# A change to a kernel

A Trainium2 kernel in raw Bass. Each change is traced through the code before it is run; then its result is given, and at the end why.

## The inputs

From the reference program:

~~~python
kernel_name = 'mk_sandwich_d4_jaxref_r8_8b810b'
~~~

The reference program's inputs, by name, type and shape:

~~~text
L0_attn_x: float32 [8, 256, 128]
L0_attn_W_in: float32 [128, 416]
L0_attn_conv_k: float32 [4, 1, 160]
L0_attn_theta: float32 [1, 1, 32, 4, 8]
L0_attn_decay_slopes: float32 [28]
L0_attn_anchor_slopes: float32 [4]
L0_attn_score_scale: float32 [32]
L0_attn_W_re: float32 [4, 4]
L0_attn_W_im: float32 [4, 4]
L0_attn_norm_scale: float32 [8]
L0_attn_W_out: float32 [128, 128]
L0_ffn_w1: float32 [8, 512, 128]
L0_ffn_w2: float32 [8, 128, 256]
L0_ffn_router_w: float32 [8, 128]
L1_attn_Wqkv: float32 [384, 128]
L1_attn_bqkv: float32 [384]
L1_attn_Wout: float32 [128, 128]
L1_attn_bout: float32 [128]
L1_ffn_Wr: float32 [8, 128]
L1_ffn_W1: float32 [8, 128, 512]
L1_ffn_b1: float32 [8, 512]
L1_ffn_W2: float32 [8, 512, 128]
L1_ffn_b2: float32 [8, 128]
L2_attn_W_attn: float32 [128, 384]
L2_attn_W_proj: float32 [128, 128]
L2_ffn_ln1_weight: float32 [128]
L2_ffn_ln1_bias: float32 [128]
L2_ffn_ln2_weight: float32 [128]
L2_ffn_ln2_bias: float32 [128]
L2_ffn_qkv_weight: float32 [192, 128]
L2_ffn_proj_weight: float32 [128, 128]
L2_ffn_router_weight: float32 [128, 8]
L2_ffn_moe_w1: float32 [8, 128, 256]
L2_ffn_moe_w2: float32 [8, 256, 128]
L3_attn_Wc_down: float32 [128, 64]
L3_attn_Wq_up: float32 [64, 128]
L3_attn_Wkv_up: float32 [64, 16]
L3_attn_Wc_proj: float32 [128, 128]
L3_ffn_w_gate: float32 [16, 128]
L3_ffn_w1_e: float32 [16, 64, 128]
L3_ffn_w3_e: float32 [16, 64, 128]
L3_ffn_w2_e: float32 [16, 128, 64]
L3_ffn_w1_s: float32 [128, 128]
L3_ffn_w3_s: float32 [128, 128]
L3_ffn_w2_s: float32 [128, 128]
~~~

## The kernel

This version passes the check below. Parts that the changes do not touch are left out, as marked.

~~~python
from contextlib import ExitStack
import numpy as np
import concourse.bass as bass
from concourse import mybir
ALU = mybir.AluOpType
ACT = mybir.ActivationFunctionType
AX = mybir.AxisListType
F32 = mybir.dt.float32
BF16 = mybir.dt.bfloat16
POOL_GROUPS = 3
P = 128
NB, L = 8, 256
# ... lines 13 to 15 left out
(L0_ATTN, L0_FFN, L1_ATTN, L1_FFN, L2_ATTN, L2_FFN, L3_ATTN, L3_FFN) = range(8)
# ... lines 17 to 21 left out
QH = KQ * HC
CHUNKS = 4
HALF_M = NM // 2
# ... lines 25 to 27 left out
NH, HD = 16, 8
SM_SCALE = 1.0 / float(np.sqrt(np.float32(HD)))
PARTS = 7 * HD
AUG = 3
# ... lines 32 to 36 left out
E8, F8 = 8, 256
# ... lines 38 to 41 left out
NG = 4
# ... lines 43 to 65 left out
def block_program(nc, x, packs, packs_bf, out):
    ctx = ExitStack()
    with ctx:
# ... lines 69 to 77 left out
        X = sb("X", [P, NB * T, D])
# ... lines 79 to 104 left out
        QS, KS = sb("QS", [P, T * NH, SLOT], BF16), sb("KS", [P, T * NH, SLOT], BF16)
        QT, KT = sb("QT", [P, NH // 2, L], BF16), sb("KT", [P, NH // 2, L], BF16)
# ... lines 107 to 131 left out
        def there(u):
            return 0 <= u < NB
# ... lines 134 to 143 left out
        lg, ex = sb("lg", [P, T, E16]), sb("ex", [P, T, E16])
        gmx, gsm = sb("gmx", [P, T]), sb("gsm", [P, T])
# ... lines 146 to 164 left out
        PSB = PS[:].bitcast(BF16)
# ... lines 166 to 170 left out
        GATES = {l: PS[:, b, o:o + T * E16].rearrange("p (t e) -> p t e", t=T)
# ... lines 172 to 180 left out
        a_w, a_soft, a_z, a_q, a_lg, a_p, a_red, a_trig, a_pp, a_cum, a_pr, a_sum, a_arg, a_sil, a_ty, a_yT = (
            sem("a_" + n) for n in "w soft z q lg p red trig pp cum pr sum arg sil ty yT".split())
        AT = {l: {n: sem(f"t{l}_{n}") for n in (own + " qkv tr m st pt pv ot otr o oT oTs").split()}
              for l, own in ((L1_ATTN, "ld ks qs kq va s mx mtr mev"), (L2_ATTN, "ld ks qs kq va pn"),
                             (L3_ATTN, "ld ks qs kq va s mx mtr mev lat lats"))}
        FF = {l: {n: sem(f"f{l}_{n}") for n in ("gate ge gx g y o oc " + own).split()}
              for l, own in ((L0_FFN, "hn sg"), (L1_FFN, ""), (L2_FFN, "c rk"), (L3_FFN, "hn sg cn c cT"))}
        m_ld, m_kp, m_vp = sem("m_ld"), sem("m_kp"), sem("m_vp")
        m_xst, m_xrs, m_st, m_rs, m_n1, m_tr, m_n1T, m_qkv, m_sc, m_ex, m_ao, m_aT, m_aTs, m_y = (
            sem("m_" + n) for n in "xst xrs st rs n1 tr n1T qkv sc ex ao aT aTs y".split())
        run = RUN
        order = {l: n for n, l in enumerate(run)}
# ... lines 193 to 198 left out
        tail0, k = {}, 0
# ... lines 200 to 206 left out
        COPIES = {L1_ATTN: 4, L2_ATTN: 4, L3_ATTN: 3}
        LOADS = {L1_ATTN: 2, L2_ATTN: 2, L3_ATTN: 1}
        KEY_HEADS = {L1_ATTN: NH, L2_ATTN: NH, L3_ATTN: 1}
# ... lines 210 to 222 left out
        def split_keys(engine, l):
            nk = KEY_HEADS[l]
            kn = slice(0, T * NH, NH) if nk == 1 else slice(0, T * NH)
            cur, dst = kf[:, 0:T * nk], KS[:].rearrange("p n (s d) -> p n s d", d=HD)[:, kn]
# ... lines 227 to 238 left out
            engine.sem_inc(AT[l]["ks"], 1)
        def split_queries(engine, l, par):
            dst = QSs[par].rearrange("p n (s d) -> p n s d", d=HD)
# ... lines 242 to 248 left out
            engine.tensor_tensor(dst[:, :, 2:6:3, :], spread(qf[:], 2), spread(dst[:, :, 1, :], 2), ALU.subtract)
            engine.drain()
            engine.sem_inc(AT[l]["qs"], 1)
        def own_head(l):
            n = order[l]
            return n == 0 or run[n - 1] == L2_FFN
        hTs = (hT, hN[:])
        shares_of = (cw, cwn)
        LAST_CHUNKS = 5
# ... lines 258 to 263 stand in the diff
        def key_products(engine, u, n):
            t, g, ns = n // NG, n % NG, u + 1
# ... lines 266 to 268 left out
        def value_products(engine, u, n):
            t, g, ns = n // NG, n % NG, u + 1
            return engine.tensor_tensor(prod[:, n, 0:4 * HD * ns].rearrange("p (q d s) -> p q d s", q=4, s=ns),
                                        short(ex2, u)[:, 4 * n:4 * n + 4, :].unsqueeze(2).to_broadcast([P, 4, HD, ns]),
                                        VC[:, t, g, :, 0:ns].unsqueeze(1).to_broadcast([P, 4, HD, ns]), ALU.mult)
# ... lines 274 to 296 left out
        def _(pool):
# ... lines 298 to 304 left out
            def tail_rstd(count):
                rstd(tl_stat, tl_rstd, count, tmv, tve, trs)
# ... lines 307 to 314 left out
            for l in run:
# ... lines 316 to 326 left out
                if l in (L1_ATTN, L3_ATTN):
# ... lines 328 to 335 left out
                    def one(i, par):
                        if within(i, 1):
                            values_for(i + 1, 1 - par)
                        if within(i, 2):
                            head_rstd(i + (head0[l] + 4))
                            pool.wait_ge(a["ld"], (i + 3) * LOADS[l])
                            pool.wait_ge(a["tr"], (i + 2) * COPIES[l])
# ... lines 343 to 353 left out
                if l == L2_ATTN:
# ... lines 355 to 362 left out
                    def one(i, par):
                        if within(i, 1):
                            pool.wait_ge(a["ld"], (i + 2) * LOADS[l])
                            pool.wait_ge(a["tr"], (i + 1) * COPIES[l])
# ... lines 367 to 372 left out
                        if within(i, -1):
                            tail_rstd(i + tail0[l])
# ... lines 375 to 379 left out
                if l == L1_FFN:
                    behind = AT[L2_ATTN]
# ... lines 382 to 391 stand in the diff
                            split_keys(pool, L2_ATTN)
                        if i == NB - 1:
                            split_queries(pool, L2_ATTN, 0)
                    continue
                if l == L2_FFN:
                    def inner_rstd(u):
                        rstd(m_st, m_rs, u + 1, nmv, nve, nrs)
                    mine = range(T * NG - POOL_GROUPS, T * NG)
# ... lines 400 to 445 left out
                if l in FF:
                    head_rstd(head0[l] + 2)
                    if l == L0_FFN:
                        pool.wait_ge(x_done, 1 + tail0[l])
# ... lines 450 to 483 left out
        def _(act):
# ... lines 485 to 492 left out
            for l in run:
# ... lines 494 to 544 left out
                elif l in (L1_ATTN, L3_ATTN):
                    a = AT[l]
                    width, ntr, half = (2 * L if l == L1_ATTN else 384), COPIES[l], NH // 4
# ... lines 548 to 550 left out
                    def parts_copy(u, n, dst, bank=7):
                        act.wait_ge(a["tr"], u * ntr + (n + 1))
                        act.activation(dst, PSB[:, bank, 0:dst.shape[1] * L].rearrange("p (a b) -> p a b", b=L),
                                       ACT.Copy).then_inc(a["kq"], 1)
# ... lines 555 to 570 left out
                    def one(i, par):
                        A, M, B, D = within(i, 0), within(i, 1), within(i, 2), within(i, -1)
                        lo, hi = slice(0, half), slice(half, 2 * half)
# ... lines 574 to 606 left out
                elif l == L2_ATTN:
                    a, half = AT[l], NH // 4
                    lo, hi = slice(0, half), slice(half, 2 * half)
                    def parts_copy(u, n, dst, bank=7):
                        act.wait_ge(a["tr"], u * 4 + (n + 1))
                        act.activation(dst, PSB[:, bank, :].rearrange("p (a b) -> p a b", b=L),
                                       ACT.Copy).then_inc(a["kq"], 1)
# ... lines 614 to 629 left out
                    def one(i, par):
                        A, B, D = within(i, 0), within(i, 1), within(i, -1)
                        for p in range(NH // 2):
# ... lines 633 to 638 left out
                            if p == 3 and B:
                                parts_copy(i + 1, 0, KTs[1 - par][:, lo])
                            if p == 4 and D:
                                outputs_copy(i - 1)
                            if p == 4 and B:
                                parts_copy(i + 1, 1, KTs[1 - par][:, hi])
                            if p == 5 and B:
                                parts_copy(i + 1, 2, QTs[1 - par][:, lo])
# ... lines 647 to 653 stand in the diff
                    act.wait_ge(w_in["l2f"], 16)
                    def inner_copy(u):
# ... lines 656 to 658 left out
                    def short_exp(u):
                        act.wait_ge(m_sc, u + 1)
                        act.activation(short(ex2, u), short(sc2, u), ACT.Exp).then_inc(m_ex, 1)
# ... lines 662 to 664 left out
                    def gate_exp(u):
                        act.wait_ge(f["ge"], u + 1)
                        act.activation(ex[:, :, 0:E8], lg[:, :, 0:E8], ACT.Exp).then_inc(f["gx"], 1)
# ... lines 668 to 694 left out
                    gate_exp(0)
                    short_copy(1)
                    warm(ACT.Gelu_apprx_tanh)
# ... lines 698 to 712 stand in the diff
                elif l == L3_FFN:
                    f = FF[l]
                    def gate_exp(u):
                        act.wait_ge(f["ge"], u + 1)
                        act.activation(ex[:], lg[:], ACT.Exp, scale=-1.0).then_inc(f["gx"], 1)
# ... lines 718 to 732 left out
                    def result_copy(u):
                        act.wait_ge(f["o"], u * LAST_CHUNKS + (LAST_CHUNKS + 2))
                        if u:
                            act.wait_ge(x_done, u + (tail0[l] + 1))
                        act.activation(acc[:], Y, ACT.Copy).then_inc(f["oc"], 1)
# ... lines 738 to 740 left out
                    for i in range(NB):
                        for c in range(LAST_CHUNKS):
# ... lines 743 to 749 left out
                            if c == 4 and there(i + 2):
                                gate_exp(i + 2)
                    result_copy(NB - 1)
                elif l == L1_FFN:
                    f = FF[l]
# ... lines 755 to 761 stand in the diff
                    def hidden(u):
                        act.wait_ge(f["g"], u + 1)
# ... lines 764 to 767 left out
                                                 PS[:, 2 * (u % 2) + j // 2, (j % 2) * L:(j % 2 + 1) * L], ACT.Gelu,
                                                 bias=w("l1f", "b1")[:, j:j + 1])
# ... lines 770 to 781 stand in the diff
                        act.wait_ge(f["ge"], u + 1)
                        act.activation(ex[:, :, 0:E8], lg[:, :, 0:E8], ACT.Exp).then_inc(f["gx"], 1)
                    gate_exp(0)
# ... lines 785 to 796 left out
        def _(pe):
            ident = w("const", "ident")
            identb = w("cbf", "ident")
            def head_transpose(l, i):
                pe.wait_ge(hd_h, i + (head0[l] + 2))
                for t in range(T):
                    ins = pe.transpose(TR[:, t * P:(t + 1) * P], h[:, t, :], ident)
                ins.then_inc(hd_tr, 1)
            pe.wait_ge(w_in["const"], 16)
            pe.sem_inc(x_done, 1)
            for l in run:
                if own_head(l):
# ... lines 809 to 812 left out
                        ins = pe.transpose(TR[:, t * P:(t + 1) * P], h[:, t, :], ident)
# ... lines 814 to 822 stand in the diff
                def y_free(i):
                    pe.wait_ge(x_done, i + (tail0[l] + 1))
                if l == L0_ATTN:
# ... lines 826 to 845 left out
                    def cumulate(u, c):
# ... lines 847 to 850 left out
                        for g in range(2):
                            dst = PS[:, 2 + 2 * (c % 2) + g, :]
# ... lines 853 to 908 left out
                elif l in (L1_ATTN, L3_ATTN):
# ... lines 910 to 912 left out
                    ntr, half, rows = COPIES[l], NH // 4, PARTS + AUG
# ... lines 914 to 1228 left out
                elif l == L2_FFN:
                    f, GATE = FF[l], GATES[l]
# ... lines 1231 to 1233 left out
                    pe.sem_inc(f["oc"], 2)
# ... lines 1235 to 1260 left out
                    def router(u):
                        pe.wait_ge(hd_hT, u + (head0[l] + 2))
                        if u == 1:
                            pe.wait_ge(f["oc"], 3)
                        for t in range(T):
                            ins = pe.matmul(GATE[:, t, 0:E8], hTs[u % 2][:, t * P:(t + 1) * P], w("l2f", "router"),
                                            start=True, stop=True)
                        ins.then_inc(f["gate"], 1)
# ... lines 1269 to 1275 left out
                    def up(u, c):
                        pe.wait_ge(f["y"], u * E8 + (c + 1))
                        for b in range(2):
                            ins = pe.matmul(PS[:, 2 * (c % 2), b * L:(b + 1) * L],
                                            w("l2f", "w1")[:, (2 * c + b) * P:(2 * c + b + 1) * P], hTs[u % 2],
                                            start=True, stop=True)
                        ins.then_inc(f["g"], 1)
                    def down(u, c):
                        pe.wait_ge(f["y"], u * E8 + (c + 3))
                        pe.wait_ge(f["oc"], u * E8 + (c + 1))
                        for t in range(T):
                            for b in range(2):
                                ins = pe.matmul(PS[:, 4 + c % 2, t * P:(t + 1) * P],
                                                y[:, c % 2, b * L + t * P:b * L + (t + 1) * P],
                                                w("l2f", "w2")[:, (2 * c + b) * D:(2 * c + b + 1) * D],
                                                start=b == 0, stop=b == 1)
                        ins.then_inc(f["o"], 1)
# ... lines 1293 to 1298 left out
                    head_transpose(l, 0)
                    inner_transpose(2)
                    short_qkv(2)
                    router(0)
                    up(0, 0)
                    short_transpose(1)
                    short_project(1)
                    earlier(0)
# ... lines 1307 to 1331 stand in the diff
                        if there(i + 2):
                            short_transpose(i + 2)
                        if there(i + 1):
                            up(i + 1, 0)
                        down(i, 7)
                        if there(i + 2):
                            short_project(i + 2)
                elif l == L3_FFN:
                    f, GATE, name = FF[l], GATES[l], "l3f"
# ... lines 1341 to 1343 left out
                    pe.sem_inc(f["oc"], 2)
# ... lines 1345 to 1349 left out
                    def router(u):
                        unit_ready(u)
                        if u == 1:
                            pe.wait_ge(f["ge"], 1)
                        for t in range(T):
                            ins = pe.matmul(GATE[:, t, 0:E16], last_hTs[u % 3][:, t * P:(t + 1) * P], w(name, "router"),
                                            start=True, stop=True)
                        ins.then_inc(f["gate"], 1)
                    def up(u, c):
# ... lines 1359 to 1378 left out
                    def down(u, c):
                        n = u * LAST_CHUNKS + c
                        pe.wait_ge(f["y"], n + 3)
                        if c == 0:
                            pe.wait_ge(f["oc"], u + 2)
# ... lines 1384 to 1411 left out
                elif l == L1_FFN:
                    f, GATE, name = FF[l], GATES[l], "l1f"
# ... lines 1414 to 1420 left out
                    def router(u):
                        unit_ready(u)
                        if u:
                            pe.wait_ge(f["ge"], u)
                        for t in range(T):
                            ins = pe.matmul(GATE[:, t, 0:E8], ones_state[u % 3][:, t * P:(t + 1) * P], w(name, "router"),
                                            start=True, stop=True)
                        ins.then_inc(f["gate"], 1)
                    def up(u):
                        unit_ready(u)
                        if u >= 2:
                            pe.wait_ge(f["y"], u - 1)
                        for j in range(4):
                            ins = pe.matmul(PS[:, 2 * (u % 2) + j // 2, (j % 2) * L:(j % 2 + 1) * L],
                                            w(name, "w1")[:, j * P:(j + 1) * P], ones_state[u % 3], start=True, stop=True)
                        ins.then_inc(f["g"], 1)
                    def down(u):
                        pe.wait_ge(f["y"], u + 1)
                        if u >= 2:
                            pe.wait_ge(f["oc"], u - 1)
# ... lines 1441 to 1447 left out
                    def project_behind():
                        pe.wait_ge(w_in["l2a"], 16)
                        unit_ready(NB)
                        pe.wait_ge(f["ge"], NB)
                        for t, bank in ((0, 4), (1, 7)):
                            pe.matmul(PS[:, bank, 0:3 * D], ones_state[NB % 3][:, t * P:(t + 1) * P], w("l2a", "wqkv"),
                                      start=True, stop=True).then_inc(behind["qkv"], 1)
                    unit_ready(0)
                    router(0)
                    state_transpose(1)
# ... lines 1458 to 1467 stand in the diff
                            project_behind()
                        else:
                            pe.wait_ge(behind["ld"], LOADS[L2_ATTN])
                            state_transpose(NB + 1)
                    down(NB - 1)
                else:
                    f, GATE = FF[l], GATES[l]
# ... lines 1475 to 1477 left out
                    pe.sem_inc(f["oc"], 2)
                    def router(src):
                        for t in range(T):
                            ins = pe.matmul(GATE[:, t, 0:E8], src[:, t * P:(t + 1) * P], w("l0f", "router"),
                                            start=True, stop=True)
                        ins.then_inc(f["gate"], 1)
                    unit_ready(0)
                    router(hT)
                    with pe.Fori(0, NB) as i:
                        unit_ready(i)
                        def up(c):
                            pe.wait_ge(f["y"], i * E8 + (c + 1))
                            for g in range(2):
                                for b in range(2):
                                    at = ((c * 2 + g) * 2 + b) * P
                                    ins = pe.matmul(PS[:, 2 * (c % 2) + g, b * L:(b + 1) * L],
                                                    w("l0f", "w1")[:, at:at + P], hT[:], start=True, stop=True)
                            ins.then_inc(f["g"], 1)
                        def down(c):
                            pe.wait_ge(f["y"], i * E8 + (c + 3))
                            pe.wait_ge(f["oc"], i * E8 + (c + 1))
# ... lines 1499 to 1516 left out
        def _(dve):
# ... lines 1518 to 1538 left out
            def tail_add(l, i, src):
                dve.wait_ge(tl_rstd, i + (tail0[l] + 1))
# ... lines 1541 to 1550 left out
            def gate_less_max(f, GATE, u):
                dve.wait_ge(f["gate"], u + 1)
                g8 = GATE[:, :, 0:E8]
# ... lines 1554 to 1557 left out
            def gate_share(f, u, cw):
                e8 = ex[:, :, 0:E8]
# ... lines 1560 to 1588 left out
            for l in run:
# ... lines 1590 to 1698 left out
                elif l in (L1_ATTN, L3_ATTN):
                    a = AT[l]
                    name = {L1_ATTN: "l1a", L3_ATTN: "l3a"}[l]
                    ntr, nk, half = COPIES[l], KEY_HEADS[l], NH // 4
# ... lines 1703 to 1724 left out
                    def parts_copy(n, dst, bank):
                        dve.wait_ge(a["tr"], n + 1)
                        dve.tensor_copy(dst, PSB[:, bank, 0:dst.shape[1] * L].rearrange("p (a b) -> p a b", b=L))\
                           .then_inc(a["kq"], 1)
                    def maximum(u, hh):
                        dve.wait_ge(a["s"], u * NH + (hh + 1))
                        keys = L if l == L1_ATTN else P
                        dve.tensor_reduce(mx[:, hh, 0:nm],
                                          PS[:, 2 + hh % 2, 0:nm * keys].rearrange("p (t k) -> p t k", t=nm),
                                          AX.X, ALU.max).then_inc(a["mx"], 1)
# ... lines 1735 to 1763 left out
                    def result_stats(u):
                        dve.wait_ge(y_ready, u + (res0[l] + 1))
                        if l == L1_ATTN:
                            dve.tensor_tensor(acc[:], Y, w(name, "bout").unsqueeze(1).to_broadcast([P, T, D]), ALU.add)
                            dve.drain()
                        tail_stats(result)
                    def one(i, par):
                        M, B, D_ = within(i, 1), within(i, 2), within(i, -1)
# ... lines 1772 to 1803 left out
                    parts_copy(ntr - 2, KT[:, 0:1] if l == L3_ATTN else KT[:, half:], 3)
# ... lines 1805 to 1811 stand in the diff
                        if t == 0 and (not isinstance(u, int) or u > 1):
# ... lines 1813 to 1815 left out
                        dve.tensor_copy(qf[:, at], PS[:, bank, 0:D].rearrange("p (a d) -> p a d", d=HD))
# ... lines 1817 to 1825 stand in the diff
                        ov = osb[:].rearrange("p t (g j d) -> p t g j d", g=NH // HG, j=HG)
# ... lines 1827 to 1829 left out
                    def weights(u, p):
# ... lines 1831 to 1833 left out
                        dve.scalar_tensor_tensor(PG[p], PG[p], 0.01, PG[p], ALU.add, ALU.mult).then_inc(a["m"], 1)
                    def one(i, par):
                        A, B, C, D_ = within(i, 0), within(i, 1), within(i, 2), within(i, -1)
                        for p in range(NH // 2):
# ... lines 1838 to 1849 left out
                            if p == 6 and D_:
# ... lines 1851 to 1858 stand in the diff
                elif l == L2_FFN:
                    f, GATE = FF[l], GATES[l]
# ... lines 1861 to 1868 left out
                    def hidden_state(u):
                        dve.wait_ge(m_xrs, u)
                        for t in range(T):
                            dve.tensor_scalar(H1[:, u * T + t, :], X[:, u * T + t, :],
                                              xmv[:, t, 0:1], xrs[:, t:t + 1], ALU.subtract, ALU.mult)
                    def inner_stats(u):
                        for t in range(T):
                            dve.bn_stats(nst[:, t, :], H1[:, u * T + t, :])
# ... lines 1877 to 1880 left out
                    def inner_norm(u):
                        dve.wait_ge(m_rs, u + 1)
                        for t in range(T):
                            ins = dve.tensor_scalar(n1[:, t, :], H1[:, u * T + t, :], nmv[:, t, 0:1],
                                                    nrs[:, t:t + 1], ALU.subtract, ALU.mult)
                        ins.then_inc(m_n1, 1)
                    mine = range(T * NG - POOL_GROUPS)
# ... lines 1888 to 1898 left out
                    def short_less_max(u):
                        sc = short(sc2, u)
                        dve.tensor_tensor(sc, sc, mx2[:].unsqueeze(2).to_broadcast([P, T * NH, u + 1]),
                                          ALU.subtract).then_inc(m_sc, 1)
# ... lines 1903 to 1924 left out
                    def result_stats():
                        for t in range(T):
                            dve.bn_stats(tst[:, t, :], acc[:, t, :])
                    def result_moments():
                        for t in range(T):
                            ins = dve.bn_aggr(tmv[:, t, :], tst[:, t, :])
                        ins.then_inc(tl_stat, 1)
                    def result_norm(u):
                        dve.wait_ge(tl_rstd, u + (tail0[l] + 1))
# ... lines 1934 to 1939 left out
                    g8, e8, r8 = GATE[:, :, 0:E8], ex[:, :, 0:E8], rank[:, :, 0:E8]
                    own8 = lambda u: shares_of[u % 2][:, :, 0:E8]
                    over8 = lambda b: b[:].unsqueeze(2).to_broadcast([P, T, E8])
                    square = lambda b: b[:, :, 0:E8 * E8].rearrange("p t (j i) -> p t j i", i=E8)
                    lower8 = w("const", "rank8").rearrange("p (a j i) -> p a j i", a=1, i=E8).to_broadcast([P, T, E8, E8])
                    def gate_max(u):
                        dve.wait_ge(f["gate"], u + 1)
                        dve.tensor_reduce(gmx[:], g8, AX.X, ALU.max)
                    def gate_less(u):
                        dve.tensor_tensor(lg[:, :, 0:E8], g8, over8(gmx), ALU.subtract).then_inc(f["ge"], 1)
                    def gate_sum(u):
                        dve.wait_ge(f["gx"], u + 1)
                        dve.tensor_reduce(gsm[:], e8, AX.X, ALU.add)
                    def gate_inverse():
                        return dve.reciprocal(gsm[:], gsm[:])
                    def gate_parts(u):
                        dve.tensor_tensor(own8(u), e8, over8(gsm), ALU.mult)
# ... lines 1957 to 1979 left out
                    def combine(u, c):
                        dve.wait_ge(f["o"], u * E8 + (c + 3))
                        for t in range(T):
                            ins = dve.scalar_tensor_tensor(acc[:, t, :], PS[:, 4 + c % 2, t * P:(t + 1) * P],
                                                           shares_of[u % 2][:, t, c:c + 1],
                                                           H1[:, u * T + t, :] if c == 0 else acc[:, t, :],
                                                           ALU.mult, ALU.add)
                        ins.then_inc(f["oc"], 1)
# ... lines 1988 to 2069 left out
                    gate_inverse().then_inc(f["rk"], 1)
# ... lines 2071 to 2076 left out
                    for i in range(NB):
                        g, s, n = i + 1, i + 2, i + 3
                        G, S, N = there(g), there(s), there(n)
                        if S:
                            some_key_products(s, mine)
                        if N:
                            outer_stats(n)
                        dve.drain()
                        if N:
                            outer_moments()
                        combine(i, 0)
                        if S:
                            short_scores(s)
                        dve.drain()
# ... lines 2091 to 2149 stand in the diff
                            dve.drain()
                            counted(g)
                        combine(i, 5)
                        dve.drain()
                        if G:
                            gate_inverse().then_inc(f["rk"], 1)
                        if S:
# ... lines 2157 to 2184 left out
                elif l == L3_FFN:
                    f, GATE = FF[l], GATES[l]
# ... lines 2187 to 2189 left out
                    def logits(u):
                        dve.wait_ge(f["gate"], u + 1)
                        dve.tensor_scalar(lg[:], GATE, -80.0, None, ALU.max).then_inc(f["ge"], 1)
                    def plus_one(u):
                        dve.wait_ge(f["gx"], u + 1)
# ... lines 2195 to 2262 left out
                    def result_stats(u):
                        dve.wait_ge(f["oc"], u + 3)
                        for t in range(T):
                            dve.bn_stats(tst[:, t, :], acc[:, t, :])
                    def result_moments():
                        for t in range(T):
                            ins = dve.bn_aggr(tmv[:, t, :], tst[:, t, :])
                        ins.then_inc(tl_stat, 1)
# ... lines 2271 to 2330 left out
                    for i in range(NB):
                        g, s = i + 1, i + 2
                        G, S, D_ = there(g), there(s), there(i - 1)
# ... lines 2334 to 2416 left out
                    result_stats(NB - 1)
                    dve.drain()
                    result_moments()
                    dve.drain()
                    result_norm(NB - 1)
                    dve.drain()
                    result_add(NB - 1)
# ... lines 2424 to 2430 stand in the diff
                        for t in range(T):
                            dve.bn_stats(hst[:, t, :], X[:, (u % NB) * T + t, :])
# ... lines 2433 to 2436 left out
                    def result(u):
                        dve.wait_ge(f["o"], u + 1)
                        dve.tensor_tensor(acc[:], Y1[u % 2], w("l1f", "b2").unsqueeze(1).to_broadcast([P, T, D]), ALU.add)\
                           .then_inc(f["oc"], 1)
# ... lines 2441 to 2443 left out
                    def result_stats():
                        for t in range(T):
                            dve.bn_stats(tst[:, t, :], acc[:, t, :])
                    def result_moments():
                        for t in range(T):
                            ins = dve.bn_aggr(tmv[:, t, :], tst[:, t, :])
                        ins.then_inc(tl_stat, 1)
                    def result_norm(u):
                        dve.wait_ge(tl_rstd, u + (tail0[l] + 1))
                        for t in range(T):
                            dve.tensor_scalar(tn[:, t, :], acc[:, t, :], tmv[:, t, 0:1], trs[:, t:t + 1],
                                              ALU.subtract, ALU.mult)
                    def result_add(u):
                        dve.tensor_tensor(X[:, u * T:(u + 1) * T, :], X[:, u * T:(u + 1) * T, :], tn[:], ALU.add)\
                           .then_inc(x_done, 1)
                    def gate_max(u):
# ... lines 2460 to 2473 stand in the diff
                            at = slice(t * NH, (t + 1) * NH)
                            part = lambda n: PS[:, bank, n * D:(n + 1) * D].rearrange("p (a d) -> p a d", d=HD)
# ... lines 2476 to 2481 left out
                    gate_max(0)
                    dve.drain()
                    gate_less(0)
                    head_norm(X, 1, head0[l] + 2)
                    dve.drain()
# ... lines 2487 to 2539 stand in the diff
                        dve.tensor_copy(cw[:, :, 0:E8], cwn[:, :, 0:E8])
                        dve.drain()
                    def combine(u, c):
# ... lines 2543 to 2550 left out
                        ins.then_inc(f["oc"], 1)
# ... lines 2552 to 2617 left out
def kernel(**inputs):
# ... lines 2619 to 2632 left out
    arrays = {
# ... lines 2634 to 2641 left out
        "l0f": _pack(PACKS["l0f"], dict(
            router=v["L0_ffn_router_w"].T, w1=v["L0_ffn_w1"].transpose(2, 0, 1),
# ... lines 2644 to 2647 left out
        "l1f": _pack(PACKS["l1f"], dict(
            router=v["L1_ffn_Wr"].T, w1=v["L1_ffn_W1"][E8 - 1], b1=v["L1_ffn_b1"][E8 - 1].reshape(4, P).T,
# ... lines 2650 to 2656 left out
        "l3a": _pack(PACKS["l3a"], dict(
            down=v["L3_attn_Wc_down"], up=np.concatenate([v["L3_attn_Wq_up"], v["L3_attn_Wkv_up"]], axis=1),
# ... lines 2659 to 2671 left out
~~~

## The check

Each version is built for the chip and then run in the instruction-level simulator with its race detector on. The run must end, and the outputs must be finite and agree with the reference within bounds. A version can fail by a data race, a semaphore race, a deadlock, NaN or inf, wrong values, a read of memory that it has not written, or a refusal by the build. The simulator fills memory that was never written with NaN and refuses most reads of bytes that still belong to an earlier tile. The race detector takes semaphore waits and drains, with what follows from them, as order. Queue order serves between TensorE's matmuls and transposes, except in the row-tile case below; on another engine it does not order a compute instruction's write after an earlier compute instruction's read, whatever the distance. It also counts as data races, when nothing orders them, two engines on one PSUM bank and 32-partition quadrant, reads included; two matmuls from different row tiles of one tiling mode into one bank and quadrant; and two Pool instructions in which different Q7 cores both read or both write the same 16 partitions, the cores being counted from each operand's start partition. A wait on an engine's compute instruction covers its earlier compute instructions. Most reads of SBUF or PSUM bytes last written under another tensor's name are refused, padding included.

## Change 1, to the kernel above

~~~diff
--- before.py
+++ after.py
@@ -258,6 +258,7 @@
         last_hTs = (hT, hN[:], oT[:])
         ones_state = last_hTs
         hidden_of = lambda u, c: cb[:, 2 * (u % 2) + c]
+        half_of = lambda b, u: b[:, :, E8 * (u % 2):E8 * (u % 2) + E8]
         Y1 = [PS[:, 5 + n, 0:L].rearrange("p (t d) -> p t d", t=T) for n in range(2)]
         def short(room, u):
             return room[:].rearrange("p a b -> p (a b)")[:, 0:T * NH * (u + 1)].rearrange("p (h s) -> p h s", s=u + 1)
@@ -382,10 +383,10 @@
                     head_rstd(head0[l] + 2)
                     head_rstd(head0[l] + 3)
                     for i in range(NB + 1):
+                        if there(i - 1):
+                            tail_rstd(i + tail0[l])
                         if i + 3 <= NB + 1:
                             head_rstd(i + (head0[l] + 4))
-                        if there(i - 1):
-                            tail_rstd(i + tail0[l])
                         if i == NB - 2:
                             pool.wait_ge(behind["ld"], LOADS[L2_ATTN])
                             pool.sem_inc(pool_turn, 1)
@@ -647,7 +648,9 @@
                             if p == 6 and B:
                                 parts_copy(i + 1, 3, QTs[1 - par][:, hi])
                     parts_copy(0, 0, KT[:, lo], 2)
+                    parts_copy(0, 1, KT[:, hi], 3)
                     parts_copy(0, 2, QT[:, lo], 0)
+                    parts_copy(0, 3, QT[:, hi], 1)
                     iterations(act, l, one)
                 elif l == L2_FFN:
                     f = FF[l]
@@ -698,15 +701,15 @@
                     for i in range(NB):
                         for c in range(E8):
                             hidden(i, c)
-                            if c == 1 and there(i + 1):
+                            if c == 2 and there(i + 1):
                                 state_copy(i + 1)
                             if c == 3 and there(i + 2):
                                 short_exp(i + 2)
                             if c == 3 and there(i + 1):
                                 gate_exp(i + 1)
-                            if c == 5 and there(i + 3):
+                            if c == 6 and there(i + 3):
                                 inner_copy(i + 3)
-                            if c == 6 and there(i + 3):
+                            if c == 7 and there(i + 3):
                                 short_load(i + 3)
                             if c == 7 and there(i + 2):
                                 short_copy(i + 2)
@@ -755,7 +758,7 @@
                     act.wait_ge(w_in["l1f"], 16)
                     def gate_exp(u):
                         act.wait_ge(f["ge"], u + 1)
-                        act.activation(ex[:, :, 0:E8], lg[:, :, 0:E8], ACT.Exp).then_inc(f["gx"], 1)
+                        act.activation(half_of(ex, u), half_of(lg, u), ACT.Exp).then_inc(f["gx"], 1)
                     def state_copy(u):
                         act.wait_ge(hd_tr, u + (head0[l] + 1))
                         act.activation(ones_state[u % 3], TR, ACT.Copy).then_inc(hd_hT, 1)
@@ -770,12 +773,11 @@
                         ins.then_inc(f["y"], 1)
                     gate_exp(0)
                     state_copy(1)
-                    gate_exp(1)
                     for i in range(NB):
                         hidden(i)
+                        if there(i + 1):
+                            gate_exp(i + 1)
                         state_copy(i + 2)
-                        if there(i + 2):
-                            gate_exp(i + 2)
                 else:
                     f, GATE = FF[l], GATES[l]
                     def gate_exp(u):
@@ -814,9 +816,7 @@
                     ins.then_inc(hd_tr, 1)
                 if order[l] == 1:
                     pe.wait_ge(cbf_ready, 1)
-                if l == L2_ATTN:
-                    pe.wait_ge(FF[L1_FFN]["oc"], NB)
-                elif order[l]:
+                if order[l] and l != L2_ATTN:
                     pe.wait_ge(x_done, 1 + tail0[l])
                 def unit_ready(i):
                     pe.wait_ge(hd_hT, i + (head0[l] + 1))
@@ -1307,25 +1307,25 @@
                     for i in range(NB):
                         up(i, 1)
                         down(i, 0)
-                        if there(i + 1):
-                            head_transpose(l, i + 1)
                         up(i, 2)
                         down(i, 1)
                         if there(i + 1):
-                            router(i + 1)
+                            head_transpose(l, i + 1)
                         up(i, 3)
                         down(i, 2)
+                        if there(i + 1):
+                            router(i + 1)
                         up(i, 4)
                         down(i, 3)
                         up(i, 5)
                         down(i, 4)
+                        up(i, 6)
                         if there(i + 3):
                             inner_transpose(i + 3)
-                        up(i, 6)
                         down(i, 5)
+                        up(i, 7)
                         if there(i + 3):
                             short_qkv(i + 3)
-                        up(i, 7)
                         if there(i + 1):
                             earlier(i + 1)
                         down(i, 6)
@@ -1458,10 +1458,10 @@
                     router(1)
                     for i in range(NB):
                         up(i)
+                        if there(i - 1):
+                            down(i - 1)
                         if i < NB - 1:
                             state_transpose(i + 2)
-                        if there(i - 1):
-                            down(i - 1)
                         if there(i + 2):
                             router(i + 2)
                         elif i == NB - 2:
@@ -1805,7 +1805,7 @@
                     parts_copy(ntr - 1, QT[:, half:], 1)
                     iterations(dve, l, one)
                 elif l == L2_ATTN:
-                    a, half = AT[l], NH // 4
+                    a = AT[l]
                     def load_qkv(u, t, par, bank=7):
                         if t == 0 and (not isinstance(u, int) or u > 0):
                             dve.wait_ge(a["qs"], u)
@@ -1817,9 +1817,6 @@
                         dve.tensor_copy(kf[:, at], PS[:, bank, D:2 * D].rearrange("p (a d) -> p a d", d=HD))
                         dve.tensor_scalar(vfs[par][:, at], PS[:, bank, 2 * D:3 * D].rearrange("p (a d) -> p a d", d=HD),
                                           1e-3, None, ALU.mult).then_inc(a["ld"], 1)
-                    def parts_copy(n, dst, bank):
-                        dve.wait_ge(a["tr"], n + 1)
-                        dve.tensor_copy(dst, PSB[:, bank, :].rearrange("p (a b) -> p a b", b=L)).then_inc(a["kq"], 1)
                     def normalise(u):
                         dve.wait_ge(a["otr"], u + 1)
                         O = PS[:, 4:6, :].rearrange("p b (g t j r) -> p t (b g) j r", g=2, t=T, j=HG)
@@ -1851,8 +1848,6 @@
                                 tail_add(l, i - 1, Y)
                             if p == 7 and C:
                                 load_qkv(i + 2, 0, par)
-                    parts_copy(1, KT[:, half:], 3)
-                    parts_copy(3, QT[:, half:], 1)
                     head_stats(X, 2)
                     load_qkv(1, 0, 1)
                     iterations(dve, l, one)
@@ -2091,59 +2086,60 @@
                         combine(i, 1)
                         if S:
                             short_max(s)
+                        dve.drain()
+                        if S:
+                            short_less_max(s)
+                        if N:
+                            hidden_state(n)
+                        dve.drain()
+                        combine(i, 2)
+                        if N:
+                            inner_stats(n)
                         if G:
                             gate_max(g)
                         dve.drain()
-                        if S:
-                            short_less_max(s)
                         if G:
                             gate_less(g)
                         if N:
-                            hidden_state(n)
-                        dve.drain()
-                        combine(i, 2)
-                        if N:
-                            inner_stats(n)
-                        dve.drain()
-                        if N:
                             inner_moments()
                         combine(i, 3)
-                        if G:
-                            gate_sum(g)
                         if S:
                             short_sum(s)
                         dve.drain()
-                        if G:
-                            gate_inverse()
                         if S:
                             dve.reciprocal(sm2[:], sm2[:])
                             value_products(dve, s, 0)
                             value_products(dve, s, 1)
+                        if G:
+                            gate_sum(g)
+                        dve.drain()
+                        if G:
+                            gate_inverse()
+                        if N:
+                            inner_norm(n)
                         dve.drain()
                         if G:
                             gate_parts(g)
-                        if N:
-                            inner_norm(n)
+                        if S:
+                            value_products(dve, s, 2)
                         dve.drain()
                         if G:
                             compared(g)
-                        if S:
-                            value_products(dve, s, 2)
+                        combine(i, 4)
                         dve.drain()
                         if G:
                             ties()
-                        combine(i, 4)
+                        if S:
+                            value_products(dve, s, 3)
                         dve.drain()
                         if G:
                             beaten()
                         if S:
-                            value_products(dve, s, 3)
+                            for m in mine[4:]:
+                                value_products(dve, s, m)
                         dve.drain()
                         if G:
                             ranked()
-                        if S:
-                            for m in mine[4:]:
-                                value_products(dve, s, m)
                         dve.drain()
                         if G:
                             chosen(g)
@@ -2424,7 +2420,7 @@
                 elif l == L1_FFN:
                     f, GATE = FF[l], GATES[l]
                     behind = AT[L2_ATTN]
-                    g8, e8 = GATE[:, :, 0:E8], ex[:, :, 0:E8]
+                    g8 = GATE[:, :, 0:E8]
                     over8 = lambda b: b[:].unsqueeze(2).to_broadcast([P, T, E8])
                     shares1 = (cw, cwn)
                     def state_stats(u):
@@ -2460,14 +2456,14 @@
                         dve.wait_ge(f["gate"], u + 1)
                         dve.tensor_reduce(gmx[:], g8, AX.X, ALU.max)
                     def gate_less(u):
-                        dve.tensor_tensor(lg[:, :, 0:E8], g8, over8(gmx), ALU.subtract).then_inc(f["ge"], 1)
+                        dve.tensor_tensor(half_of(lg, u), g8, over8(gmx), ALU.subtract).then_inc(f["ge"], 1)
                     def gate_sum(u):
                         dve.wait_ge(f["gx"], u + 1)
-                        dve.tensor_reduce(gsm[:], e8, AX.X, ALU.add)
+                        dve.tensor_reduce(gsm[:], half_of(ex, u), AX.X, ALU.add)
                     def gate_inverse():
                         dve.reciprocal(gsm[:], gsm[:])
                     def gate_parts(u):
-                        dve.tensor_tensor(shares1[u % 2][:, :, 0:E8], e8, over8(gsm), ALU.mult)
+                        dve.tensor_tensor(shares1[u % 2][:, :, 0:E8], half_of(ex, u), over8(gsm), ALU.mult)
                     def load_behind():
                         dve.wait_ge(behind["qkv"], LOADS[L2_ATTN])
                         for t, bank in ((0, 4), (1, 7)):
@@ -2487,53 +2483,45 @@
                     state_stats(2)
                     dve.drain()
                     state_moments()
-                    gate_sum(0)
-                    dve.drain()
-                    gate_inverse()
-                    dve.drain()
-                    gate_parts(0)
-                    gate_max(1)
-                    dve.drain()
-                    gate_less(1)
                     for i in range(NB + 1):
                         t, g, s, n = i - 1, i + 1, i + 2, i + 3
                         if s == NB + 1:
                             load_behind()
+                        if there(g):
+                            gate_max(g)
                         if s <= NB + 1:
                             head_norm(X, s % NB, s + (head0[l] + 1))
+                        dve.drain()
+                        if there(g):
+                            gate_less(g)
                         if there(t):
                             result(t)
                         dve.drain()
                         if there(t):
                             result_share(t)
+                        dve.drain()
+                        if there(t):
+                            result_stats()
+                        if there(i):
+                            gate_sum(i)
+                        dve.drain()
+                        if there(t):
+                            result_moments()
+                        if there(i):
+                            gate_inverse()
+                        dve.drain()
+                        if there(i):
+                            gate_parts(i)
                         if n <= NB + 1:
                             state_stats(n)
                         dve.drain()
-                        if there(t):
-                            result_stats()
                         if n <= NB + 1:
                             state_moments()
-                        dve.drain()
-                        if there(t):
-                            result_moments()
-                        if there(g):
-                            gate_sum(g)
-                        dve.drain()
-                        if there(g):
-                            gate_inverse()
-                        if there(s):
-                            gate_max(s)
-                        dve.drain()
-                        if there(g):
-                            gate_parts(g)
-                        if there(s):
-                            gate_less(s)
-                        dve.drain()
                         if there(t):
                             result_norm(t)
                             dve.drain()
                             result_add(t)
-                            dve.drain()
+                        dve.drain()
                 else:
                     f, GATE = FF[l], GATES[l]
                     def take_shares():
~~~

### Trace

1. Hunks in order.
- `half_of(b, u)`: new view, columns 0:8 or 8:16 of a 16-wide room.
- Pool L1_FFN: `tail_rstd` now precedes `head_rstd`.
- ACT L2_ATTN: takes copies 1 and 3 (banks 3 and 1, `kq`).
- ACT L2_FFN: `state_copy`, `inner_copy` and `short_load` each one chunk later.
- ACT L1_FFN: `gate_exp` on halves of `lg`/`ex`; `gate_exp(i + 1)` before `state_copy(i + 2)`.
- PE: the `oc` wait at L2_ATTN entry goes.
- PE L2_FFN: `head_transpose`, `router`, `inner_transpose`, `short_qkv` later.
- PE L1_FFN: `down(i - 1)` before `state_transpose(i + 2)`.
- DVE L2_ATTN: its `parts_copy` and two calls go.
- DVE L2_FFN: gate chain later, drains regrouped.
- DVE L1_FFN: halves, gate chain inside the loop.

2. Halves. `lg` and `ex` are `[P, T, E16]`, so u=0 uses columns 0:8 and u=1 uses 8:16, in bounds and disjoint. Each is written first: `gate_less(1)` fills the upper half of `lg` before `ge` reaches 2, and `gate_exp(1)` waits for 2. Can `gate_less(2)` overwrite `lg` under `gate_exp(0)`? `gate_less(2)` is in trip 1; trip 0's `gate_sum(0)` waited `gx` >= 1. Can `gate_exp(2)` overwrite `ex` under `gate_parts(0)`? It waits `ge` >= 3, given by trip 1's `gate_less(2)`, after the drains that follow `gate_parts(0)`. While `gate_sum(0)` reads half 0, `gate_exp(1)` may write half 1, which shares no byte.

3. `gmx`, `gsm` and shares. `gate_max(g)`, drain, `gate_less(g)`; `gate_sum(i)`, drain, `gate_inverse`, drain, `gate_parts(i)`. Shares of unit i are written in trip i and read by `result_share` in trip i+1. In trip i `result_share(i-1)` reads the other parity. Every read-after-write has a drain.

4. L1_FFN dependency cycle? Trip 0: `gate_max(1)` needs `router(1)`, issued before PE's loop, which needs `ge` >= 1 (`gate_less(0)`, before the DVE loop) and `state_copy(1)`, before ACT's loop. PE: `up(0)`, then `state_transpose(2)` after `head_norm` of state 2, whose `state_moments` precedes the loop. `router(2)` needs `ge` >= 2, from `gate_less(1)` in trip 0.
Middle trip 4: `gate_max(5)` needs `router(5)` of PE trip 3; `result(3)` needs `down(3)` of PE trip 4, which follows only `up(4)` and needs `hidden(3)` and `oc` >= 2. ACT trip 4: `hidden(4)`, `gate_exp(5)`, `state_copy(6)`, needing `up(4)`, `gate_less(5)` and `head_norm` of 6, all ahead of `result(3)`. No edge runs backwards.

5. Last trips. PE trip 6 runs `up(6)`, `down(5)`, `state_transpose(8)`, `project_behind`, which needs `ge` >= 8: `gate_less(7)` is in DVE trip 6. `unit_ready(8)` needs `state_copy(8)`, ACT trip 6, after `gate_exp(7)`. `load_behind` starts DVE trip 7 and needs `qkv` 2. PE trip 7 then waits `ld` 2 before `state_transpose(9)`. ACT trip 7 skips `gate_exp(8)`. Complete.

6. Pool order. DVE trip i now emits `result_moments(t)` before `state_moments(n)`; Pool takes `tail_rstd` then `head_rstd` in that order. `result_norm(t)` waits only on the first. At i=6 Pool finishes both before it waits on `behind["ld"]`, and DVE trip 6 does not need that wait. `hmv` for n is rewritten only after trip i's `head_norm` and drains.

7. Rooms in L1_FFN. Does `state_copy(i+2)` overwrite a state still read? Slot (i+2)%3 last held unit i-1; `hd_tr` comes from `state_transpose(i+2)`, after `up(i)` and hence after `up(i-1)` and `router(i-1)`. `acc`: `result_norm`, drain, `result_add`, drain, next `result`. The dedented final drain still covers this.

8. Entry to L2_ATTN without `oc` >= 8. What did it protect? DVE reads of `Y1`, banks 5 and 6, by `result(6)` and `result(7)`. `down(7)` only waits `oc` >= 6. The initial transposes go to banks 2, 3, 0, 1 (the copies' arguments). Those were read by ACT `hidden`, and `down(7)` waits `y` >= 8, which orders them. Banks 4 and 5 hold O in `normalise`; the value products use weights that DVE signals by `m`, behind `result(7)` on DVE. The Y output is gated by `y_free(i)`: `x_done` >= `tail0` + 1, beyond L1_FFN's last add. The matmul lines of L2_ATTN are left out; no printed line puts an earlier PE write into bank 5 or 6.

9. Copies on ACT. Each reads a whole bank, 1024 bf16 = 4 x 256, matching `KT[:, hi]` and `QT[:, hi]`. The Trainium skill's PSUM page allows ScalarE reads of any dtype. ACT order is n = 0, 1, 2, 3 with `tr` >= 1..4, four `kq` increments as before. All increments of `kq` now come from ACT.

10. DVE lost waits `tr` >= 2 and >= 4. The next DVE writer is `load_qkv(1, 0, 1)` into `qf`, `kf`, `vfs[1]`. `dve.wait_ge(a["qs"], u)` with u=1 covers Pool's `split_queries(…, 0)`, which drains before its increment, and `split_keys` before it. Nothing DVE reads came from the removed copies.

11. L2_FFN, PE against ACT, trip i. `y` has two initial credits, so `up(i, c)` needs `hidden(i, c-2)` and `down(i, c)` needs `hidden(i, c)`. `state_copy(i+1)` follows `hidden(i, 2)`; its transpose follows `down(i, 1)` and `up(i, 2)`: feasible. `router(i+1)` follows `down(i, 2)`. `inner_transpose` follows `up(i, 6)`, so `inner_copy` after `hidden(i, 6)` is reachable; `short_qkv` follows `up(i, 7)`, `short_load` follows `hidden(i, 7)`. Does `short_project` lose cover now that `down(i, 7)` no longer implies `short_load`? On ACT, `short_load(i+3)` still precedes `short_copy(i+2)`, whose result the projection uses.

12. L2_FFN GATE. `gate_max(g)` comes after `combine(i, 2)`, which needs `down(i, 2)`; the router is right after. GATE reuse: `router(i+1)` follows `down(i, 2)`, whose `oc` credit implies `combine(i, 0)`, after `gate_less(i)` of the earlier trip. `inner_transpose` awaits the state from `inner_norm(n)`, behind `gate_less` on DVE, so a shared bank would be ordered as well. `gate_sum` follows `combine(i, 3)`; `gate_exp` needs only `gate_less` and ACT's chunk 3. No cycle.

13. DVE drains there. `combine` 1, drain, 2, drain, 3, drains, 4, drain, 5: `acc` is ordered. `gate_parts`, `compared`, `ties`, `beaten`, `ranked`, `chosen` are each a drain apart. `inner_stats`, drain, `inner_moments` holds. `value_products` 0 to 4 all still precede the later `if S`.

14. Forecast: no fault is reached in the printed lines. The riskiest new freedom is PE entering L2_ATTN while DVE reads bank 6; it should close with `pe.wait_ge(x_done, i + (tail0[l] + 1))` and the DVE-given `m`. The remaining doubt is in the unseen L2_ATTN matmul lines. A pass is expected.

Verdict before the run: it passes the check (chance of passing: 84 in 100).

### Result

The version passed the check.

## Why change 1 passed

A near version failed with a data race:

~~~text
RaceCondition: Single-core race (core 0)
WRITE(ex) without proper synchronization with prior op READ(ex) which is DVE instruction #1141, but this WRITE is only synchronized with DVE instructions through #1138.
Prior Instruction I-11768 : DVE TensorTensor out=[dt.float32@cw_set:[[32, 128], [16, 2], [1, 8]]] in=[dt.float32@ex_set:[[32, 128], [16, 2], [1, 8]], dt.float32@gsm_set:[[2, 128], [1, 2], [0, 8]]] op=AluOpType.mult 
Current Instruction I-2136 : ACT Activation wait:S[f3_ge]>=2 out=[dt.float32@ex_set:[[32, 128], [16, 2], [1, 8]]] in=[dt.float32@lg_set:[[32, 128], [16, 2], [1, 8]], 0, 1, 0] func=ActivationFunctionType.Exp  update:S[f3_gx]++1
~~~

From that version to this one:

~~~diff
--- before.py
+++ after.py
@@ -259,4 +259,5 @@
         ones_state = last_hTs
         hidden_of = lambda u, c: cb[:, 2 * (u % 2) + c]
+        half_of = lambda b, u: b[:, :, E8 * (u % 2):E8 * (u % 2) + E8]
         Y1 = [PS[:, 5 + n, 0:L].rearrange("p (t d) -> p t d", t=T) for n in range(2)]
         def short(room, u):
@@ -758,5 +759,5 @@
                     def gate_exp(u):
                         act.wait_ge(f["ge"], u + 1)
-                        act.activation(ex[:, :, 0:E8], lg[:, :, 0:E8], ACT.Exp).then_inc(f["gx"], 1)
+                        act.activation(half_of(ex, u), half_of(lg, u), ACT.Exp).then_inc(f["gx"], 1)
                     def state_copy(u):
                         act.wait_ge(hd_tr, u + (head0[l] + 1))
@@ -2420,5 +2421,5 @@
                     f, GATE = FF[l], GATES[l]
                     behind = AT[L2_ATTN]
-                    g8, e8 = GATE[:, :, 0:E8], ex[:, :, 0:E8]
+                    g8 = GATE[:, :, 0:E8]
                     over8 = lambda b: b[:].unsqueeze(2).to_broadcast([P, T, E8])
                     shares1 = (cw, cwn)
@@ -2456,12 +2457,12 @@
                         dve.tensor_reduce(gmx[:], g8, AX.X, ALU.max)
                     def gate_less(u):
-                        dve.tensor_tensor(lg[:, :, 0:E8], g8, over8(gmx), ALU.subtract).then_inc(f["ge"], 1)
+                        dve.tensor_tensor(half_of(lg, u), g8, over8(gmx), ALU.subtract).then_inc(f["ge"], 1)
                     def gate_sum(u):
                         dve.wait_ge(f["gx"], u + 1)
-                        dve.tensor_reduce(gsm[:], e8, AX.X, ALU.add)
+                        dve.tensor_reduce(gsm[:], half_of(ex, u), AX.X, ALU.add)
                     def gate_inverse():
                         dve.reciprocal(gsm[:], gsm[:])
                     def gate_parts(u):
-                        dve.tensor_tensor(shares1[u % 2][:, :, 0:E8], e8, over8(gsm), ALU.mult)
+                        dve.tensor_tensor(shares1[u % 2][:, :, 0:E8], half_of(ex, u), over8(gsm), ALU.mult)
                     def load_behind():
                         dve.wait_ge(behind["qkv"], LOADS[L2_ATTN])
~~~

The easiest place to break was the router softmax of L1_FFN. The new DVE loop issues `gate_less(g)` near the top of a trip and `gate_sum(i)`, `gate_parts(i)` later. In trip 0, `gate_less(1)` therefore raises `ge` to 2 before `gate_parts(0)` has read `ex`. ACT may then start `gate_exp(1)`.

The near version kept one 8-column room. Its message shows that pair: the ACT Activation with `wait:S[f3_ge]>=2` writes `ex`, while the DVE mult into `cw_set` (`shares1[0]`, so u = 0) reads it. Its wait covers DVE only through #1138, and the read is #1141.

In this version `half_of` sends `gate_exp(1)` to columns 8:16, and `gate_parts(0)` reads 0:8. Columns 0:8 are next written by `gate_exp(2)`, which needs `ge` >= 3. That comes from `gate_less(2)` in trip 1, after drains that follow `gate_parts(0)`. Before change 1 a single room sufficed, because `gate_parts(0)` and a drain preceded `gate_less(1)`.

The deciding rule, from the check as stated and the message: of the signalling engine's own compute instructions, a semaphore wait on a compute instruction covers only that one and earlier ones.

On a chip. No chip run of this version is shown, and a pass in the simulator leaves that open.

The trace in hindsight. One step slips, without changing the verdict: step 10 takes `load_qkv(1, 0, 1)` as what follows the removed copies on DVE, but the call `head_stats(X, 2)`, whose body is left out, comes before it and was not checked. Step 2 decided it: it follows `gate_exp(2)` to `ge` >= 3 and sets half 0 against half 1, which is the pair in the near version's message once the halves are taken away. Step 14 ranks PE's entry into L2_ATTN as riskiest instead; the result settles that doubt for the simulator only. Rested on left-out lines: step 8 (the L2_ATTN matmuls, the value of `tail0`), step 6 (`hmv` is not printed), step 11 (the initial `y` credits and the body of `short_project`).

To carry over. When a signal to another engine is moved ahead of reads of the buffer which that engine will overwrite, check that the next write goes to another half or itself waits on a later signal, and that any write to the same half waits on a signal carried by a compute instruction or a drain issued after those reads.
